# A change to a kernel

A Trainium2 kernel in raw Bass. Each change is traced through the code before it is run; then its result is given, and at the end why.

## The inputs

From the reference program:

~~~python
kernel_name = 'mk_perceiver_d2_seqx_r2_989c77'
~~~

The reference program's inputs, by name, type and shape:

~~~text
x: float32 [1, 512, 512]
ctx_1024: float32 [1, 8192, 512]
L0_xattn_W_Q: float32 [512, 512]
L0_xattn_b_Q: float32 [512]
L0_xattn_W_K: float32 [512, 512]
L0_xattn_b_K: float32 [512]
L0_xattn_W_V: float32 [512, 512]
L0_xattn_b_V: float32 [512]
L0_xattn_W_O: float32 [512, 512]
L0_xattn_b_O: float32 [512]
L0_attn_W_in: float32 [512, 512]
L0_attn_Kx: float32 [256, 1, 3]
L0_attn_Kz: float32 [256, 1, 3]
L0_attn_W_xproj: float32 [48, 256]
L0_attn_W_dt: float32 [256, 32]
L0_attn_b_dt: float32 [256]
L0_attn_A_log: float32 [256, 8]
L0_attn_D: float32 [256]
L0_attn_W_out: float32 [512, 512]
L0_ffn_wg: float32 [512, 8]
L0_ffn_W1: float32 [8, 512, 2048]
L0_ffn_b1: float32 [8, 2048]
L0_ffn_W2: float32 [8, 2048, 512]
L0_ffn_b2: float32 [8, 512]
L1_xattn_in_proj_weight: float32 [1536, 512]
L1_xattn_in_proj_bias: float32 [1536]
L1_xattn_out_w: float32 [512, 512]
L1_xattn_out_b: float32 [512]
L1_attn_Wq: float32 [512, 512]
L1_attn_Wk: float32 [512, 512]
L1_attn_Wv: float32 [512, 512]
L1_attn_Wb: float32 [512, 4]
L1_attn_conv_q: float32 [4, 512]
L1_attn_conv_k: float32 [4, 512]
L1_attn_conv_v: float32 [4, 512]
L1_attn_g_rms: float32 [128]
L1_attn_Wo: float32 [512, 512]
L1_attn_ln_g: float32 [512]
L1_attn_ln_b: float32 [512]
L1_ffn_router_w: float32 [8, 512]
L1_ffn_router_b: float32 [8]
L1_ffn_gate_w: float32 [8, 2048, 512]
L1_ffn_up_w: float32 [8, 2048, 512]
L1_ffn_down_w: float32 [8, 512, 2048]
~~~

## The kernel

This version passes the check below. Parts that the changes do not touch are left out, as marked.

~~~python
from contextlib import ExitStack
import concourse.bass as bass
from concourse import mybir
F32 = mybir.dt.float32
F32R = mybir.dt.float32r
I32 = mybir.dt.int32
U32 = mybir.dt.uint32
ALU = mybir.AluOpType
ACT = mybir.ActivationFunctionType
X = mybir.AxisListType.X
P = 128
TOK, D = 512, 512
TT, KD = TOK // P, D // P
# ... lines 14 to 17 left out
HEADS, DH = 16, 32
EPS = 1e-5
INNER, DSTATE, DTRANK = 256, 8, 32
DHEADS = 4
# ... lines 22 to 32 left out
    def up(self):
        self.total += self.unit
        return self.sem, self.unit
    def at(self, n):
        assert n > 0
        return self.sem, self.base + n * self.unit
# ... lines 39 to 41 left out
class Core:
# ... lines 43 to 46 left out
        self.psum = ctx.enter_context(nc.psum_tensor("psum", [P, 8, 512], F32))
        self.bank = [self.psum[:, b, :] for b in range(8)]
# ... lines 49 to 56 left out
    def signals(self, stage, names):
        return [self.semaphore(stage, n) for n in names.split()]
# ... lines 59 to 63 left out
        for engine in (self.pe, self.act, self.dve, self.pool, self.sp):
# ... lines 65 to 72 left out
class ProjectContext:
# ... lines 74 to 79 left out
    BESIDE = {"statistics": 9, "root": 10, "rows": 12, "turn": 16, "columns": 17, "query": (24, 28, 32, 36),
# ... lines 81 to 84 left out
        self.c, self.A, self.S, self.x, self.const, self.attention = c, A, S, x, const, attention
    def run(self):
        c, a = self.c, self.attention
        with ExitStack() as st:
# ... lines 89 to 94 left out
            self.nothing = c.sb(st, "nothing", [P, D], side="right")
            self.vrow = c.sb(st, "vrow", [P, HEADS, CHUNK // P, DH], side="right")
            self.w_high, self.w_low, self.ctx_high, self.ctx_low = c.signals(st, "w_high w_low ctx_high ctx_low")
            self.k_made, self.v_made, self.k_high, self.k_low, self.v_copied = c.signals(st, "k_made v_made k_high k_low v_copied")
            self.w_in = c.landings(st, "w_in_0 w_in_1 w_in_2 w_in_3")
            self.ctx_in, self.bias_in, self.x_in = c.landings(st, "ctx_in bias_in x_in")
            self.zeroed, = c.signals(st, "zeroed")
# ... lines 102 to 122 left out
        A, S, a = self.A, self.S, self.attention
# ... lines 124 to 182 left out
        w, cparts, bank, a = self.w, self.cparts, self.c.bank, self.attention
# ... lines 184 to 216 left out
    def on_act(self, act):
# ... lines 218 to 233 left out
        def beside(i):
            if i == self.BESIDE["root"]:
                a.norm.root_on_act(act)
            if i == self.BESIDE["columns"]:
# ... lines 238 to 246 left out
        for m in range(self.CHUNKS):
# ... lines 248 to 250 left out
            for b in range(KD):
# ... lines 252 to 255 left out
                act.activation(self.kparts[:, b, 0, :], self.c.bank[self.K_BANK + b % 2], ACT.Identity, bias=self.bk[:, l, b:b + 1]).then_inc(*self.k_high.up())
# ... lines 257 to 269 left out
    def on_dve(self, dve):
# ... lines 271 to 275 left out
        def beside(i):
# ... lines 277 to 279 left out
            if i == self.BESIDE["rows"]:
# ... lines 281 to 313 left out
class LateValues:
    ROOM, TILES, PRODUCTS = 4, CHUNK // P, 3 * KD
    def __init__(self, c, S, st, late, banks):
        self.c, self.S, self.late, self.banks = c, S, late, [c.bank[b] for b in banks]
# ... lines 318 to 321 left out
        self.made, self.copied = c.signals(st, "late_made late_copied")
    def hold_weights(self, st, side="left"):
        self.rows = self.c.sb(st, f"late_rows{self.late[0]}", [P, 2, HEADS, self.TILES, DH], side=side)
        self.w = self.c.sb(st, f"late_w{self.late[0]}", [P, 2, KD, D], F32R, side=side)
    def hold_context(self, st, side="left"):
# ... lines 327 to 334 left out
    def store(self, sp, i):
        sp.wait_ge(*self.copied.at((i + 1) * self.TILES))
        sp.dma_start(values_of_chunk(self.S, 1, ProjectContext.LATE[self.late[0] + i]), self.rows[:, i % 2].rearrange("p h t d -> p h (t d)")).then_inc(*self.out[i % 2].up())
# ... lines 338 to 351 left out
    def on_act(self, act, u):
# ... lines 353 to 356 left out
        act.copy(self.rows[:, i % 2, :, t, :], self.banks[u % 2].rearrange("p (h d) -> p h d", h=HEADS)).then_inc(*self.copied.up())
class Normalize:
    def __init__(self, c, st, x, name, banks=range(KD), left=True):
        self.c, self.x, self.left = c, x, left
        self.taken = 0 if left else TT
        self.rows = c.sb(st, name + "_rows", [P, TT, D])
        self.cols = c.sb(st, name + "_cols", [P, KD, TOK])
# ... lines 364 to 367 left out
        self.stat, self.root, self.row, self.turned, self.col = c.signals(st, f"{name}_stat {name}_root {name}_row {name}_turned {name}_col")
# ... lines 369 to 371 left out
    def statistics_on_dve(self, dve):
# ... lines 373 to 380 left out
        dve.tensor_scalar(self.std[:, :, 0], self.mv[:, :, 1], EPS, None, ALU.add).then_inc(*self.stat.up())
    def rows_on_dve(self, dve):
        dve.wait_ge(*self.root.at(1))
        dve.reciprocal(self.std[:, :, 0], self.std[:, :, 1]).then_inc(*self.stat.up())
        dve.wait_ge(*self.stat.at(self.taken + TT + 2))
        for t in range(TT):
            dve.tensor_scalar(self.rows[:, t, :], self.x[:, t, :], self.mv[:, t, 0:1], self.std[:, t, 0:1], ALU.subtract, ALU.mult).then_inc(*self.row.up())
# ... lines 388 to 390 left out
    def root_on_act(self, act):
        act.wait_ge(*self.stat.at(self.taken + TT + 1))
        act.activation(self.std[:, :, 1], self.std[:, :, 0], ACT.Sqrt).then_inc(*self.root.up())
    def columns_on_act(self, act):
        for t in range(TT):
            act.wait_ge(*self.turned.at(t + 1))
            act.copy(self.cols[:, :, t * P:(t + 1) * P], self.banks[t].rearrange("p (k n) -> p k n", k=KD)).then_inc(*self.col.up())
    def on_pe(self, pe):
        for t in range(TT):
            pe.wait_ge(*self.row.at(t + 1))
            for k in range(KD):
                last = pe.transpose(self.banks[t][:, k * P:(k + 1) * P], self.rows[:, t, k * P:(k + 1) * P], self.c.ident[:])
# ... lines 403 to 409 left out
class CrossAttention:
# ... lines 411 to 426 left out
    def __init__(self, c, A, S, x, l, late=None):
        self.c, self.A, self.S, self.x, self.l, self.late = c, A, S, x, l, late
# ... lines 429 to 445 left out
    def hold(self, st):
# ... lines 447 to 463 left out
        self.q_made, self.q_f, self.q_high, self.q_low = c.signals(st, "q_made q_f q_high q_low")
        self.first, self.first_read, self.columns, self.negated, self.ones_row = c.signals(st, "first_scores first_read maxima_columns maxima_negated ones_row")
# ... lines 466 to 469 left out
        self.norm = Normalize(c, st, self.x, f"ln_a{l}", banks, left=l == 1)
# ... lines 471 to 497 left out
    def run(self):
        c, l = self.c, self.l
        with ExitStack() as st:
# ... lines 501 to 510 left out
            self.rows = c.sb(st, f"head_rows{l}", [P, TT, D])
            self.at = c.sb(st, f"heads{l}", [P, KD, TOK])
            self.wo_in, = c.landings(st, "wo_in")
            self.second, self.second_half, self.exp, self.half = c.signals(st, "second_scores second_half exp_done exp_half")
            self.sum_pool, self.sum_dve, self.weighed, self.taken = c.signals(st, "sum_by_pool sum_by_dve block_weighed partial_taken")
            self.folded, self.inverse, self.finished, self.biased = c.signals(st, "head_folded total_inverse head_finished head_biased")
            self.at_turned, self.at_copied, self.out_made, self.out_added = c.signals(st, "at_turned at_copied out_made out_added")
# ... lines 518 to 525 left out
        for at, which in ((0, 0), (1, 1), (2, 0)):
# ... lines 527 to 531 left out
        for at, which in ((0, 0), (1, 0), (2, 1)):
# ... lines 533 to 565 left out
    def query_on_pe(self, pe, b):
# ... lines 567 to 569 left out
        linear_t(pe, self.q_banks[b], self.wq, self.norm.cols, b).then_inc(*self.q_made.up())
# ... lines 571 to 587 left out
    def ones_on_act(self, act, s, part):
        act.copy(self.ks[s][part][3 * DH:self.KROWS, :], self.c.ones[3 * DH:self.KROWS, 0:1].to_broadcast([1, self.PART])).then_inc(*self.ones_row.up())
# ... lines 590 to 624 left out
        part, at = divmod(keys, self.PART)
# ... lines 626 to 632 left out
    def first_on_dve(self, dve, k):
# ... lines 634 to 636 left out
        if i == self.UNITS - 1:
            dve.wait_ge(*self.first_read.at(k + 1))
            dve.tensor_reduce(self.col_max[:], self.maxima[:, h % 2], X, ALU.max).then_inc(*self.columns.up())
            if h > 1:
                dve.wait_ge(*self.row_in[h % 2].at(TT * (h // 2)))
            dve.wait_ge(*self.columns.at(h + 1))
            dve.tensor_scalar(self.neg_max[:, h % 2, :], self.col_max[:], -1.0, None, ALU.mult).then_inc(*self.negated.up())
    def on_pe(self, pe):
        c, ks, qs, vs, pt, bank = self.c, self.ks, self.qs, self.vs, self.pt, self.c.bank
# ... lines 646 to 709 left out
        def turn_heads(k):
            pe.wait_ge(*self.biased.at((k + 1) * HEADS // KD))
            b = k if k < self.EARLY_OUT else self.SECOND_BANK + 1
            for t in range(TT):
                last = pe.transpose(bank[b][:, t * P:(t + 1) * P], self.rows[:, t, k * P:(k + 1) * P], c.ident[:])
# ... lines 715 to 789 left out
    def on_dve(self, dve):
        bank = self.c.bank
        def finish_head(h):
            folded = bank[self.OUT_BANK][:, 0:TT * (DH + 1)].rearrange("p (t d) -> p t d", t=TT)
            dve.wait_ge(*self.folded.at(h + 1))
            dve.reciprocal(self.total[:, :, None], folded[:, :, DH:DH + 1]).then_inc(*self.inverse.up())
            dve.wait_ge(*self.inverse.at(h + 1))
            rows = self.rows[:, :, h * DH:(h + 1) * DH]
            dve.tensor_tensor(rows, folded[:, :, 0:DH], self.total[:, :, None].to_broadcast([P, TT, DH]), ALU.mult).then_inc(*self.finished.up())
# ... lines 799 to 801 left out
            dve.tensor_tensor(rows, rows, self.bv[:, None, h * DH:(h + 1) * DH].to_broadcast([P, TT, DH]), ALU.add).then_inc(*self.biased.up())
# ... lines 803 to 833 left out
class SelectiveScan:
# ... lines 835 to 838 left out
        self.c, self.A, self.S, self.x = c, A, S, x
    def run(self):
        c, CB = self.c, self.CB
        with ExitStack() as st:
# ... lines 843 to 848 left out
            self.summed = c.sb(st, "conv_sum", [P, KD, TOK])
# ... lines 850 to 865 left out
            self.edge, self.h_made, self.h_copied, self.tap, self.silued = c.signals(st, "edge h_made h_copied conv_tap silued")
            self.proj_made, self.dt_copied, self.bc_done, self.dt_made = c.signals(st, "proj_made dt_copied bc_done dt_made")
            self.soft_in, self.soft_abs, self.soft_act, self.soft_out, self.clipped = c.signals(st, "soft_in soft_abs soft_act soft_out clipped")
            self.decayed, = c.signals(st, "decayed")
            self.bc_out, self.term_in = c.landings(st, "bc_out_0 bc_out_1"), c.landings(st, "term_in_0 term_in_1")
            self.step, self.scanned, self.weighed, self.added = c.signals(st, "scan_step scanned state_weighed state_added")
            self.y_made, self.out_made, self.x_added = c.signals(st, "y_made scan_out_made scan_x_added")
# ... lines 873 to 903 left out
    def on_pe(self, pe):
        c, CB, bank = self.c, self.CB, self.c.bank
# ... lines 906 to 908 left out
        for b in range(KD):
            linear_t(pe, bank[b], self.w_in, self.norm.cols, b).then_inc(*self.h_made.up())
        pe.wait_ge(*self.chan_in.at(2))
        pe.wait_ge(*self.silued.at(CB))
# ... lines 913 to 929 left out
        pe.wait_ge(*self.silued.at(KD))
# ... lines 931 to 942 left out
    def on_act(self, act):
        c, CB, bank = self.c, self.CB, self.c.bank
        self.norm.on_act(act)
        def silu(b):
            act.wait_ge(*self.tap.at((b + 1) * self.TAPS))
            act.activation(self.conv[:, b, :], self.summed[:, b, :], ACT.Silu).then_inc(*self.silued.up())
# ... lines 949 to 957 left out
        for which in range(2):
            act.activation(self.bc[:, which, :], bank[5 + which][0:DSTATE, :], ACT.Tanh, scale=(-1.0, 1.0)[which]).then_inc(*self.bc_done.up())
        act.wait_ge(*self.soft_abs.at(1))
        act.activation(self.soft_tmp[:], self.soft_tmp[:], ACT.Exp, scale=-1.0).then_inc(*self.soft_act.up())
        act.wait_ge(*self.soft_act.at(1))
        act.activation(self.soft_tmp[:], self.soft_tmp[:], ACT.Ln, bias=1.0).then_inc(*self.soft_act.up())
        def decays(i):
            if i >= self.RING:
                act.wait_ge(*self.scanned.at(i - self.RING + 1))
            act.activation(self.decay[:, i % self.RING, :], self.delta[i % CB], ACT.Exp, scale=self.rate[:, i % CB, i // CB:i // CB + 1]).then_inc(*self.decayed.up())
# ... lines 968 to 972 left out
    def on_dve(self, dve):
        c, CB, bank, chan = self.c, self.CB, self.c.bank, self.chan
# ... lines 975 to 980 left out
        for b in range(KD):
            dve.wait_ge(*self.h_copied.at(b + 1))
            dve.tensor_scalar(self.summed[:, b, :], self.padded[:, b, 0:TOK], chan[:, b, 0:1], None, ALU.mult).then_inc(*self.tap.up())
            for j in range(1, self.TAPS):
                dve.wait_ge(*self.tap.at(self.TAPS * b + j))
                dve.scalar_tensor_tensor(self.summed[:, b, :], self.padded[:, b, j:j + TOK], chan[:, b, j:j + 1], self.summed[:, b, :], ALU.mult, ALU.add).then_inc(*self.tap.up())
# ... lines 987 to 1005 left out
        dve.wait_ge(*self.silued.at(KD))
# ... lines 1007 to 1029 left out
class Router:
    def __init__(self, c, st, l, norm, wr, br):
        n = f"route{l}_"
        self.c, self.norm, self.wr, self.br = c, norm, wr, br
# ... lines 1034 to 1040 left out
        self.scored, self.logit, self.top, self.indexed, self.hot_made = c.signals(st, f"{n}scored {n}logit {n}top {n}indexed {n}hot")
        self.chosen_made, self.counted, self.rank_made = c.signals(st, f"{n}chosen {n}counted {n}rank")
    def scores_on_pe(self, pe):
        pe.wait_ge(*self.norm.col.at(KD))
        for t in range(TT):
            for k in range(KD):
                last = pe.matmul(self.c.bank[4][:, t * EXPERTS:(t + 1) * EXPERTS], self.norm.cols[:, k, t * P:(t + 1) * P], self.wr[:, k, :], start=k == 0, stop=k == KD - 1)
# ... lines 1048 to 1057 left out
    def best_on_dve(self, dve):
# ... lines 1059 to 1069 left out
        dve.tensor_tensor(self.hot[:], self.c.iota[:, None, None, 0:EXPERTS].to_broadcast([P, TT, 2, EXPERTS]),
                          self.indexf[:, :, 0:2, None].to_broadcast([P, TT, 2, EXPERTS]), ALU.is_equal).then_inc(*self.hot_made.up())
# ... lines 1072 to 1077 left out
class Experts:
# ... lines 1079 to 1081 left out
    def __init__(self, c, A, S, x, l, out=None):
        self.c, self.A, self.S, self.x, self.l, self.out = c, A, S, x, l, out
# ... lines 1084 to 1087 left out
    def run(self):
        c, l = self.c, self.l
        with ExitStack() as st:
# ... lines 1091 to 1127 left out
            self.zeroed, self.plan, self.exped, self.slot_made, self.rows_known = c.signals(st, "zeroed plan exped slot_made rows_known")
            self.high, self.low = c.signals(st, "piece_high piece_low")
            self.x_turned, self.xg_high, self.xg_low = c.signals(st, "x_turned xg_high xg_low")
            self.used, self.silu, self.h_done, self.h_turned, self.gelu, self.ht_high, self.ht_low = c.signals(st, "piece_used silu_done h_done h_turned gelu_done ht_high ht_low")
            self.y_done, self.x_added = c.signals(st, "y_done x_added")
            self.first_ranked, self.selected = c.signals(st, "first_ranked selected")
            self.placed, self.spread_made, self.spread_turned, self.spread_copied, self.last_made = c.signals(st, "placed spread_made spread_turned spread_copied last_made")
# ... lines 1135 to 1189 left out
    def plan_top1_on_dve(self, dve):
# ... lines 1191 to 1205 left out
        dve.reciprocal(weight, total).then_inc(*plan.up())
# ... lines 1207 to 1210 left out
        dve.tensor_tensor(prod[:], hot, self.c.iota[:, None, 0:EXPERTS].to_broadcast([P, TT, EXPERTS]), ALU.mult).then_inc(*plan.up())
# ... lines 1212 to 1225 left out
    def plan_top2_on_dve(self, dve):
# ... lines 1227 to 1240 left out
        dve.reciprocal(w1, w2).then_inc(*plan.up())
# ... lines 1242 to 1259 left out
        dve.tensor_tensor(prod[:], prod[:], more[:, None, :].to_broadcast([P, TT, EXPERTS]), ALU.mult).then_inc(*plan.up())
        dve.tensor_tensor(self.chosen[:], router.rank[:], own[:, None, :].to_broadcast([P, TT, EXPERTS]), ALU.add).then_inc(*plan.up())
# ... lines 1262 to 1274 left out
        dve.tensor_tensor(self.owner[:], end[0:1, None, :].to_broadcast([1, MORE1, EXPERTS]),
                          c.iota[0:1, 0:MORE1, None].to_broadcast([1, MORE1, EXPERTS]), ALU.is_le).then_inc(*plan.up())
# ... lines 1277 to 1317 left out
    def on_pool(self, pool):
        pool.wait_ge(*self.norm.row.at(TT))
        for n in range(self.choices):
            pool.wait_ge(*self.rows_known.at(n + 1))
            for t in range(TT):
                pool.indirect_dma_start(self.S["x_slots"], bass.IndirectOffsetOnAxis(ap=self.row_of[:, n, t:t + 1], axis=0), self.norm.rows[:, t, :], None).then_inc(*self.x_sent.up())
# ... lines 1324 to 1329 left out
    def back(self, t, n):
        return (self.norm.rows[:, t, :], self.norm.cols[:, t, :])[n]
    def on_pe(self, pe):
        c, bank, ht, cut, JB = self.c, self.c.bank, self.ht, self.cut, self.JB
        def select_x():
            pe.wait_ge(*self.selected.at(TT))
            for k in range(KD):
                for t in range(TT):
                    last = pe.matmul(bank[self.X_BANK][:, k * P:(k + 1) * P], self.norm.rows[:, t, k * P:(k + 1) * P], self.select[:, t, :], start=t == 0, stop=t == TT - 1)
# ... lines 1339 to 1410 left out
        bank, JB, last_piece = self.c.bank, self.JB, self.tiles * self.pieces
# ... lines 1412 to 1461 left out
        bank, JB, last_piece = self.c.bank, self.JB, self.tiles * self.pieces
# ... lines 1463 to 1491 left out
        for g in range(self.EARLY_LOWS, self.AHEAD):
            low(g)
        x_low(0)
        for j in range(self.tiles):
            g, per = j * self.pieces + self.AHEAD, self.pieces // FB - 1
            if j + 1 == self.SPREAD_TILE:
                self.spread_last_on_dve(dve)
            for fb in range(FB):
                for i in range(per):
                    low(g + per * fb + i)
                leave_hidden(j, fb)
                if fb:
                    leave_turned(j, fb - 1)
            for db in range(FB):
                low(g + self.pieces - FB + db)
                if db == 0:
                    leave_turned(j, FB - 1)
                if db == 1 and j + 1 < self.tiles:
                    x_low(j + 1)
            if not self.two:
                if j > 1:
                    dve.wait_ge(*self.y_out[j % 2].at(j // 2))
                if j + 1 == self.tiles:
                    add_back()
                dve.wait_ge(*self.used.at((j + 1) * self.pieces))
                dve.wait_ge(*self.bias2_in[j % 2].at(j // 2 + 1))
                dve.tensor_tensor(self.yrow[:, j % 2, :], bank[self.OUT_BANK], self.bias2[:, j % 2, :], ALU.add).then_inc(*self.y_done.up())
        if self.two:
            add_back()
        for t in range(TT):
            dve.wait_ge(*self.last_made.at(t + 1))
            dve.wait_ge(*self.x_added.at((t + 1) * self.choices))
            dve.tensor_tensor(self.x[:, t, :], self.x[:, t, :], bank[t], ALU.add).then_inc(*self.x_added.up())
            if not self.two:
                dve.wait_ge(*self.x_added.at(TT * self.choices + t + 1))
                leave_statistics(self.c, dve, self.x, t)
def over_heads(mask):
    return mask[:, None, :].to_broadcast([P, DHEADS, P])
def heads_of(bank):
    return bank.rearrange("p (h n) -> p h n", h=DHEADS)
def flat(a):
    return a.rearrange("p h n -> p (h n)")
class DeltaRule:
    STEPS = (LEVELS - 1) * TT
    def __init__(self, c, A, x):
        self.c, self.A, self.x = c, A, x
    def run(self):
        c = self.c
        with ExitStack() as st:
            self.w = [c.sb(st, "dw_" + n, [P, KD, D]) for n in "qkvo"]
            self.wb = c.sb(st, "dw_b", [P, KD, DHEADS])
            self.taps = c.sb(st, "taps", [P, 3, KD, CONV])
            self.g_rms = c.sb(st, "g_rms", [P, 1])
            self.ln = c.sb(st, "ln_gb", [P, 2, D])
            self.padded = c.sb(st, "dpadded", [P, 2, TOK + CONV - 1])
            self.feat = [c.sb(st, "feat_" + n, [P, DHEADS, TOK]) for n in "qkv"]
            self.conv = c.sb(st, "dconv", [P, 2, TOK])
            self.square = c.sb(st, "dsquare", [P, 2, TOK])
            self.beta = c.sb(st, "beta", [P, TT, DHEADS])
            self.lengths = c.sb(st, "lengths", [P, 2 * DHEADS * TT])
            self.diag = c.sb(st, "diag", [P, 2, TT, P])
            self.below, self.below_t, self.inv, self.inv_t, self.qk, self.vrow, self.krow = (
                c.sb(st, n, [P, TT, DHEADS, P]) for n in ("d_below", "d_below_t", "d_inv", "d_inv_t", "d_qk", "d_vrow", "d_krow"))
            self.prod = c.sb(st, "d_prod", [P, 2, DHEADS, P])
            self.state = c.sb(st, "d_state", [P, 2, DHEADS, P])
            self.rhs = c.sb(st, "d_rhs", [P, DHEADS, P])
            self.u = c.sb(st, "d_u", [P, 2, DHEADS, P])
            self.o = c.sb(st, "d_o", [P, TT, DHEADS, P])
            self.rms = c.sb(st, "d_rms_of", [P, 2, TT, DHEADS])
            self.stats = c.sb(st, "y_stats", [P, TT, 6])
            self.mv = c.sb(st, "y_mv", [P, TT, 2])
            self.std = c.sb(st, "y_std", [P, TT, 2])
            self.norm = Normalize(c, st, self.x, "ln_d")
            self.w_in = c.landings(st, "dq_in dk_in dv_in do_in")
            self.small_in, = c.landings(st, "small_in")
            self.zeroed, self.x_biased, self.made, self.copied, self.tap, self.silued = c.signals(st, "zeroed x_biased feat_made feat_copied d_tap d_silued")
            self.squared, self.summed, self.beta_made, self.beta_done = c.signals(st, "squared summed beta_made beta_done")
            self.length, self.rooted, self.diag_made, self.spread, self.unit = c.signals(st, "length rooted diag_made length_spread unit")
            self.gram_made, self.below_done, self.qk_made, self.qk_done = c.signals(st, "gram_made below_done qk_made qk_done")
            self.v_turned, self.v_done, self.k_turned, self.k_done, self.b_turned, self.b_done = c.signals(st, "v_turned v_done k_turned k_done b_turned b_done")
# ... lines 1572 to 1578 stand in the diff
            self.features_on_act(c.act)
            self.features_on_pe(c.pe)
            self.features_on_pool(c.pool)
            self.inverse_on_dve(c.dve)
            self.inverse_on_act(c.act)
            self.inverse_on_pe(c.pe)
            self.inverse_on_pool(c.pool)
            self.chunks_on_dve(c.dve)
            self.chunks_on_act(c.act)
            self.chunks_on_pe(c.pe)
            self.chunks_on_pool(c.pool)
            self.output_on_pe(c.pe)
            self.output_on_act(c.act)
            self.output_on_dve(c.dve)
            c.barrier()
    def loads(self, sp):
        for to, n, landed in zip(self.w, "qkvo", self.w_in):
            sp.dma_start(to[:], self.A["d_w" + n]).then_inc(*landed.up())
        sp.dma_start(self.taps[:], self.A["d_taps"]).then_inc(*self.small_in.up())
        sp.dma_start(self.wb[:], self.A["d_wb"]).then_inc(*self.small_in.up())
        sp.dma_start(self.g_rms[:], self.A["d_rms"]).then_inc(*self.small_in.up())
        sp.dma_start(self.ln[:, 0, :], self.A["d_lng"].partition_broadcast(P)).then_inc(*self.small_in.up())
        sp.dma_start(self.ln[:, 1, :], self.A["d_lnb"].partition_broadcast(P)).then_inc(*self.small_in.up())
    def four(self, pe, bank, lhs, rhs):
        for h in range(DHEADS):
            last = pe.matmul(bank[:, h * P:(h + 1) * P], lhs(h), rhs(h), start=True, stop=True)
        return last
    def four_transposes(self, pe, bank, of):
        for h in range(DHEADS):
            last = pe.transpose(bank[:, h * P:(h + 1) * P], of(h), self.c.ident[:])
        return last
    def features_on_pe(self, pe):
        bank, cols = self.c.bank, self.norm.cols
        def sum_squares(n):
            pe.wait_ge(*self.squared.at(n + 1))
            for t in range(TT):
                last = pe.matmul(bank[4][:, n * TT + t:n * TT + t + 1], self.square[:, n % 2, t * P:(t + 1) * P], self.c.ones[:, 0:1], start=True, stop=True)
            last.then_inc(*self.summed.up())
        self.norm.on_pe(pe)
        pe.wait_ge(*self.norm.col.at(KD))
        for n in range(3 * DHEADS):
            if n % DHEADS == 0:
                pe.wait_ge(*self.w_in[n // DHEADS].at(1))
            if n > 1:
                pe.wait_ge(*self.copied.at(n - 1))
            linear_t(pe, bank[n % 2], self.w[n // DHEADS], cols, n % DHEADS).then_inc(*self.made.up())
            if 2 < n < 2 * DHEADS + 3:
                sum_squares(n - 3)
        pe.wait_ge(*self.small_in.at(5))
        for t in range(TT):
            for k in range(KD):
                last = pe.matmul(bank[5][:, t * DHEADS:(t + 1) * DHEADS], cols[:, k, t * P:(t + 1) * P], self.wb[:, k, :], start=k == 0, stop=k == KD - 1)
        last.then_inc(*self.beta_made.up())
        for m in range(2 * DHEADS):
            pe.wait_ge(*self.diag_made.at(m + 1))
            if m > 1:
                pe.wait_ge(*self.unit.at(m - 1))
            pe.matmul(bank[6 + m % 2], self.c.ones[:], self.diag[:, m % 2].rearrange("p t n -> p (t n)"), start=True, stop=True).then_inc(*self.spread.up())
    def features_on_act(self, act):
        bank = self.c.bank
        def silu(n):
            act.wait_ge(*self.tap.at(CONV * (n + 1)))
            act.activation(self.feat[n // DHEADS][:, n % DHEADS, :], self.conv[:, n % 2, :], ACT.Silu).then_inc(*self.silued.up())
        act.wait_ge(*self.zeroed.at(1))
        self.norm.on_act(act)
        for n in range(3 * DHEADS):
            act.wait_ge(*self.made.at(n + 1))
            if n > 1:
                act.wait_ge(*self.tap.at(CONV * (n - 1)))
            act.copy(self.padded[:, n % 2, CONV - 1:], bank[n % 2]).then_inc(*self.copied.up())
            if n:
                silu(n - 1)
        silu(3 * DHEADS - 1)
        act.wait_ge(*self.beta_made.at(1))
        act.activation(self.beta[:], bank[5][:, 0:TT * DHEADS].rearrange("p (t h) -> p t h", t=TT), ACT.Sigmoid).then_inc(*self.beta_done.up())
        act.wait_ge(*self.length.at(1))
        act.activation(self.lengths[:], self.lengths[:], ACT.Sqrt).then_inc(*self.rooted.up())
    def features_on_dve(self, dve):
        bank, taps = self.c.bank, self.taps
        dve.memset(self.padded[:, :, 0:CONV - 1], 0.0).then_inc(*self.zeroed.up())
        self.norm.on_dve(dve)
        dve.wait_ge(*self.small_in.at(5))
        for n in range(3 * DHEADS):
            i, b, r = n // DHEADS, n % DHEADS, n % 2
            dve.wait_ge(*self.copied.at(n + 1))
            if n > 1:
                dve.wait_ge(*self.silued.at(n - 1))
            dve.tensor_scalar(self.conv[:, r, :], self.padded[:, r, 0:TOK], taps[:, i, b, 0:1], None, ALU.mult).then_inc(*self.tap.up())
            for j in range(1, CONV):
                dve.wait_ge(*self.tap.at(CONV * n + j))
                dve.scalar_tensor_tensor(self.conv[:, r, :], self.padded[:, r, j:j + TOK], taps[:, i, b, j:j + 1], self.conv[:, r, :], ALU.mult, ALU.add).then_inc(*self.tap.up())
        dve.wait_ge(*self.summed.at(2 * DHEADS))
        dve.tensor_scalar(self.lengths[:], bank[4][:, 0:2 * DHEADS * TT], 1e-6, None, ALU.add).then_inc(*self.length.up())
        dve.wait_ge(*self.rooted.at(1))
        dve.reciprocal(self.lengths[:], self.lengths[:]).then_inc(*self.length.up())
        for m, n in enumerate([*range(DHEADS, 2 * DHEADS), *range(DHEADS)]):
            of = self.feat[n // DHEADS][:, n % DHEADS, :]
            dve.wait_ge(*self.spread.at(m + 1))
            dve.tensor_tensor(of, of, bank[6 + m % 2], ALU.mult).then_inc(*self.unit.up())
    def features_on_pool(self, pool):
        pool.wait_ge(*self.norm.row.at(TT))
        pool.wait_ge(*self.small_in.at(5))
        for t in range(TT):
            pool.tensor_tensor(self.x[:, t, :], self.x[:, t, :], self.ln[:, 1, :], ALU.add).then_inc(*self.x_biased.up())
        for n in range(2 * DHEADS):
            of = self.feat[n // DHEADS][:, n % DHEADS, :]
            pool.wait_ge(*self.silued.at(n + 1))
            if n > 1:
                pool.wait_ge(*self.summed.at(n - 1))
            pool.tensor_tensor(self.square[:, n % 2, :], of, of, ALU.mult).then_inc(*self.squared.up())
        pool.wait_ge(*self.length.at(2))
        for m, n in enumerate([*range(DHEADS, 2 * DHEADS), *range(DHEADS)]):
            if m > 1:
                pool.wait_ge(*self.spread.at(m - 1))
            pool.tensor_tensor(self.diag[:, m % 2], self.c.ident[:, None, :].to_broadcast([P, TT, P]),
                               self.lengths[:, n * TT:(n + 1) * TT, None].to_broadcast([P, TT, P]), ALU.mult).then_inc(*self.diag_made.up())
    def inverse_on_pe(self, pe):
        c, bank = self.c, self.c.bank
        q, k, v = self.feat
        def gram(t):
            at = slice(t * P, (t + 1) * P)
            if t > 1:
                pe.wait_ge(*self.below_done.at(DHEADS * (t - 1)))
            self.four(pe, bank[t % 2], lambda h: k[:, h, at], lambda h: k[:, h, at]).then_inc(*self.gram_made.up())
        pe.wait_ge(*self.silued.at(3 * DHEADS))
        pe.wait_ge(*self.unit.at(DHEADS))
        gram(0)
        gram(1)
        for t in range(TT):
            at = slice(t * P, (t + 1) * P)
            if t:
                pe.wait_ge(*self.qk_done.at(t))
                pe.wait_ge(*self.k_done.at(t))
            else:
                pe.wait_ge(*self.unit.at(2 * DHEADS))
            self.four(pe, bank[2], lambda h: k[:, h, at], lambda h: q[:, h, at]).then_inc(*self.qk_made.up())
            self.four_transposes(pe, bank[3], lambda h: v[:, h, at]).then_inc(*self.v_turned.up())
            self.four_transposes(pe, bank[4], lambda h: k[:, h, at]).then_inc(*self.k_turned.up())
            pe.wait_ge(*self.below_done.at(DHEADS * (t + 1)))
            if t > 1:
                pe.wait_ge(*self.b_done.at(t - 1))
            self.four_transposes(pe, bank[5 + t % 2], lambda h: self.below[:, t, h, :]).then_inc(*self.b_turned.up())
            if t + 2 < TT:
                gram(t + 2)
        def first_product(i):
            t = i % TT
            pe.wait_ge(*self.masked.at(i + 1))
            if i < TT:
                pe.wait_ge(*self.inv_begun.at(2 * (t + 1)))
                pe.wait_ge(*self.inv_t_begun.at(2 * (t + 1)))
            else:
                pe.wait_ge(*self.inv_done.at(i - TT + 1))
                pe.wait_ge(*self.inv_t_done.at(i - TT + 1))
            if i > 1:
                pe.wait_ge(*self.first_copied.at(i - 1))
            self.four(pe, bank[i % 2], lambda h: self.diag[:, i % 2, h, :], lambda h: self.inv[:, t, h, :]).then_inc(*self.first.up())
        def second_products(i):
            t, r, b = i % TT, i % 2, 2 + 2 * (i % 3)
            pe.wait_ge(*self.first_copied.at(i + 1))
            if i < 3:
                pe.wait_ge(*self.k_done.at(TT))
                pe.wait_ge(*self.b_done.at(TT))
                pe.wait_ge(*self.qk_done.at(TT))
            else:
                pe.wait_ge(*self.inv_t_done.at(i - 2))
            last = self.four(pe, bank[b + 1], lambda h: self.prod[:, r, h, :], lambda h: self.inv_t[:, t, h, :])
            if i < self.STEPS - TT:
                last = self.four(pe, bank[b], lambda h: self.inv_t[:, t, h, :], lambda h: self.prod[:, r, h, :])
            last.then_inc(*self.second.up())
        first_product(0)
        for i in range(1, self.STEPS):
            first_product(i)
            second_products(i - 1)
        second_products(self.STEPS - 1)
    def inverse_on_act(self, act):
        bank = self.c.bank
        for t in range(TT):
            act.wait_ge(*self.v_turned.at(t + 1))
            act.copy(flat(self.vrow[:, t]), bank[3]).then_inc(*self.v_done.up())
            act.wait_ge(*self.k_turned.at(t + 1))
# ... lines 1759 to 1764 left out
    def inverse_on_dve(self, dve):
        c, bank = self.c, self.c.bank
# ... lines 1767 to 1773 left out
        for t in range(TT):
            dve.wait_ge(*self.qk_made.at(t + 1))
            dve.tensor_tensor(self.qk[:, t], heads_of(bank[2]), over_heads(c.upto), ALU.mult).then_inc(*self.qk_done.up())
# ... lines 1777 to 1786 left out
        def subtract_products(i):
# ... lines 1788 to 1794 left out
            if i < self.STEPS - TT:
                dve.tensor_tensor(self.inv[:, t], self.inv[:, t], heads_of(bank[b]), ALU.subtract).then_inc(*self.inv_done.up())
            dve.tensor_tensor(self.inv_t[:, t], self.inv_t[:, t], heads_of(bank[b + 1]), ALU.subtract).then_inc(*self.inv_t_done.up())
        mask_level(0)
        mask_level(1)
        for i in range(1, self.STEPS):
            if i + 1 < self.STEPS:
                mask_level(i + 1)
            subtract_products(i - 1)
        subtract_products(self.STEPS - 1)
    def inverse_on_pool(self, pool):
        for t in range(TT):
            pool.wait_ge(*self.below_done.at(DHEADS * (t + 1)))
            pool.tensor_tensor(self.inv[:, t], self.below[:, t], over_heads(self.c.level0), ALU.mult).then_inc(*self.inv_begun.up())
            pool.wait_ge(*self.inv_begun.at(2 * t + 1))
            pool.tensor_tensor(self.inv[:, t], over_heads(self.c.ident), self.inv[:, t], ALU.subtract).then_inc(*self.inv_begun.up())
    def chunks_on_pe(self, pe):
        bank = self.c.bank
        q, k, v = self.feat
        def chunk_output(t):
            at, b = slice(t * P, (t + 1) * P), bank[4 + t % 2]
            if t > 1:
                pe.wait_ge(*self.o_done.at(t - 1))
            for h in range(DHEADS):
                pe.matmul(b[:, h * P:(h + 1) * P], q[:, h, at], self.state[:, t % 2, h, :], start=True, stop=False)
                last = pe.matmul(b[:, h * P:(h + 1) * P], self.qk[:, t, h, :], self.u[:, t % 2, h, :], start=False, stop=True)
            last.then_inc(*self.o_made.up())
        for t in range(TT):
            at, s = slice(t * P, (t + 1) * P), t % 2
            pe.wait_ge(*self.state_done.at(t + 1))
            self.four(pe, bank[0], lambda h: k[:, h, at], lambda h: self.state[:, s, h, :]).then_inc(*self.ks_made.up())
            if t:
                chunk_output(t - 1)
            pe.wait_ge(*self.rhs_done.at(2 * (t + 1)))
            pe.wait_ge(*self.inv_t_done.at(self.STEPS - TT + t + 1))
            self.four(pe, bank[1], lambda h: self.inv_t[:, t, h, :], lambda h: self.rhs[:, h, :]).then_inc(*self.u_made.up())
            pe.wait_ge(*self.u_done.at(t + 1))
            if t + 1 < TT:
                self.four(pe, bank[2], lambda h: self.krow[:, t, h, :], lambda h: self.u[:, s, h, :]).then_inc(*self.kv_made.up())
        chunk_output(TT - 1)
    def chunks_on_act(self, act):
        bank = self.c.bank
# ... lines 1837 to 1853 stand in the diff
            dve.wait_ge(*self.ks_made.at(t + 1))
            dve.wait_ge(*self.v_done.at(t + 1))
            dve.tensor_tensor(self.rhs[:], self.vrow[:, t], heads_of(bank[0]), ALU.subtract).then_inc(*self.rhs_done.up())
            dve.wait_ge(*self.rhs_done.at(2 * t + 1))
            dve.tensor_tensor(self.rhs[:], self.rhs[:], self.beta[:, t, :, None].to_broadcast([P, DHEADS, P]), ALU.mult).then_inc(*self.rhs_done.up())
            if t + 1 < TT:
                dve.wait_ge(*self.kv_made.at(t + 1))
                dve.wait_ge(*self.state_done.at(t + 1))
# ... lines 1862 to 1868 stand in the diff
            pool.tensor_tensor(self.qk[:, t], self.o[:, t], self.o[:, t], ALU.mult).then_inc(*self.o_squared.up())
    def output_on_pe(self, pe):
        bank, cols = self.c.bank, self.norm.cols
        pe.wait_ge(*self.w_in[3].at(1))
        for t in range(TT):
            pe.wait_ge(*self.scaled.at(t + 1))
            self.four_transposes(pe, bank[4 + t], lambda h: self.o[:, t, h, :]).then_inc(*self.o_turned.up())
        for t in range(TT):
            pe.wait_ge(*self.columns.at(t + 1))
            for h in range(DHEADS):
# ... lines 1879 to 1886 stand in the diff
            act.activation(self.norm.cols[:, :, t * P:(t + 1) * P], heads_of(self.c.bank[4 + t]), ACT.Identity, scale=self.g_rms[:, 0:1]).then_inc(*self.columns.up())
        for t in range(TT):
# ... lines 1889 to 1902 stand in the diff
            dve.tensor_tensor(y[:, t, :], y[:, t, :], self.c.bank[t], ALU.add).then_inc(*self.y_step.up())
            dve.wait_ge(*self.y_step.at(5 * t + 1))
            dve.bn_stats(self.stats[:, t, :], y[:, t, :]).then_inc(*self.y_step.up())
            dve.wait_ge(*self.y_step.at(5 * t + 2))
            dve.bn_aggr(self.mv[:, t, :], self.stats[:, t, :]).then_inc(*self.y_step.up())
            dve.wait_ge(*self.y_step.at(5 * t + 3))
            dve.tensor_scalar(self.std[:, t, 0:1], self.mv[:, t, 1:2], EPS, None, ALU.add).then_inc(*self.y_step.up())
            dve.scalar_tensor_tensor(y[:, t, :], y[:, t, :], self.mv[:, t, 0:1], ln[:, 0, :], ALU.subtract, ALU.mult).then_inc(*self.y_norm.up())
            dve.wait_ge(*self.y_root.at(t + 1))
            dve.reciprocal(self.std[:, t, 0:1], self.std[:, t, 1:2]).then_inc(*self.y_step.up())
            dve.wait_ge(*self.y_step.at(5 * t + 5))
            dve.wait_ge(*self.y_norm.at(2 * t + 1))
            dve.scalar_tensor_tensor(x[:, t, :], y[:, t, :], self.std[:, t, 0:1], x[:, t, :], ALU.mult, ALU.add).then_inc(*self.y_norm.up())
            dve.wait_ge(*self.y_norm.at(2 * t + 2))
            leave_statistics(self.c, dve, x, t)
def perceiver(nc, A, out):
    with ExitStack() as ctx:
        c = Core(nc, ctx)
        scratch = {
            "k": nc.dram_tensor("k_parts", [2, 2, D, KEYS], F32, kind="Internal").ap(),
            "v": nc.dram_tensor("v_heads", [2, HEADS, P, KT, DH], F32, kind="Internal").ap(),
            "x_slots": nc.dram_tensor("x_slots", [TILES1 * P, D], F32, kind="Internal").ap(),
            "y_slots": nc.dram_tensor("y_slots", [TILES1 * P, D], F32, kind="Internal").ap(),
            "late_context": nc.dram_tensor("late_context", [len(ProjectContext.LATE) * (CHUNK // P), P, 2 * KD * P], F32, kind="Internal").ap(),
            "late_weights": nc.dram_tensor("late_weights", [2, P, KD * D], F32, kind="Internal").ap(),
            "bc": nc.dram_tensor("bc_rows", [2, DSTATE, TOK], F32, kind="Internal").ap(),
            "q": nc.dram_tensor("q_parts", [2, 2, D, TOK], F32, kind="Internal").ap(),
        }
        x = c.sb(ctx, "x_rows", [P, TT, D])
        c.row_stats = c.sb(ctx, "row_stats", [P, TT, 6])
        const = c.sb(ctx, "constants", [P, CONST_COLS])
        c.ident, c.ones, c.iota, c.upto, c.lower, c.level0, c.fold, c.spare = (
            const[:, CONST_AT[n][0]:CONST_AT[n][1]] for n in ("ident", "ones", "iota", "upto", "lower", "level0", "fold", "spare"))
        c.level_t = [const[:, CONST_AT["level_t"][0] + k * P:CONST_AT["level_t"][0] + (k + 1) * P] for k in range(LEVELS)]
        with ExitStack() as st:
            attention = CrossAttention(c, A, scratch, x, 0)
            attention.hold(st)
            ProjectContext(c, A, scratch, x, const, attention).run()
            attention.run()
        SelectiveScan(c, A, scratch, x).run()
        Experts(c, A, scratch, x, 0).run()
        with ExitStack() as st:
# ... lines 1945 to 1970 left out
def arrange(np, x, ctx_1024, **w):
    def rows(a, k=None):
# ... lines 1973 to 1982 left out
    A = {
# ... lines 1984 to 1986 left out
        "wq": np.stack([rows(w["L0_xattn_W_Q"]), rows(ipw[0:D].T)]),
        "wk": np.stack([rows(w["L0_xattn_W_K"]), rows(ipw[D:2 * D].T)]),
        "wv": np.stack([rows(w["L0_xattn_W_V"]), rows(ipw[2 * D:].T)]),
        "wo": np.stack([rows(w["L0_xattn_W_O"]), rows(w["L1_xattn_out_w"].T)]),
# ... lines 1991 to 1994 left out
        "w_in": rows(w["L0_attn_W_in"].T),
        "w_out": rows(w["L0_attn_W_out"].T),
        "w_xproj": rows(w["L0_attn_W_xproj"].T),
        "w_dt": w["L0_attn_W_dt"].T,
        "chan": np.concatenate([
            rows(np.concatenate([w["L0_attn_Kx"], w["L0_attn_Kz"]]).reshape(D, 3)),
            rows(np.concatenate([w["L0_attn_b_dt"]] * 2).reshape(D, 1)),
            rows(np.concatenate([w["L0_attn_D"]] * 2).reshape(D, 1)),
            rows(np.concatenate([w["L0_attn_A_log"]] * 2))], 2),
        "moe0_router": rows(w["L0_ffn_wg"]),
# ... lines 2005 to 2007 left out
        "d_wq": rows(w["L1_attn_Wq"]), "d_wk": rows(w["L1_attn_Wk"]), "d_wv": rows(w["L1_attn_Wv"]),
        "d_wo": rows(w["L1_attn_Wo"]), "d_wb": rows(w["L1_attn_Wb"]),
        "d_taps": np.stack([rows(w["L1_attn_conv_" + n].T) for n in "qkv"], 1),
        "d_rms": w["L1_attn_g_rms"].reshape(P, 1),
        "d_lng": w["L1_attn_ln_g"], "d_lnb": w["L1_attn_ln_b"],
        "moe1_router": rows(w["L1_ffn_router_w"].T),
# ... lines 2014 to 2028 left out
~~~

## The check

Each version is built for the chip and then run in the instruction-level simulator with its race detector on. The run must end, and the outputs must be finite and agree with the reference within bounds. A version can fail by a data race, a semaphore race, a deadlock, NaN or inf, wrong values, a read of memory that it has not written, or a refusal by the build. The simulator fills memory that was never written with NaN and refuses most reads of bytes that still belong to an earlier tile.

## Change 1, to the kernel above

~~~diff
--- before.py
+++ after.py
@@ -1572,7 +1572,7 @@
             self.inv_begun, self.inv_t_begun, self.masked, self.first = c.signals(st, "inv_begun inv_t_begun masked first_product")
             self.first_copied, self.second, self.inv_done, self.inv_t_done = c.signals(st, "first_copied second_product inv_done inv_t_done")
             self.ks_made, self.rhs_done, self.u_made, self.u_done, self.kv_made, self.state_done = c.signals(st, "ks_made rhs_done u_made u_done kv_made state_done")
-            self.o_made, self.o_done, self.o_squared, self.rms_step, self.rms_root = c.signals(st, "o_made o_done o_squared rms_step rms_root")
+            self.o_made, self.o_done, self.o_squared, self.rms_step, self.rms_root, self.rms_inverse = c.signals(st, "o_made o_done o_squared rms_step rms_root rms_inverse")
             self.scaled, self.o_turned, self.columns, self.y_made, self.y_step, self.y_root, self.y_norm = c.signals(st, "scaled o_turned o_columns y_made y_step y_root y_norm")
             self.loads(c.sp)
             self.features_on_dve(c.dve)
@@ -1837,17 +1837,31 @@
         def chunk_output(t):
             act.wait_ge(*self.o_made.at(t + 1))
             act.copy(flat(self.o[:, t]), bank[4 + t % 2]).then_inc(*self.o_done.up())
+        def root(t):
+            act.wait_ge(*self.rms_step.at(2 * t + 2))
+            act.activation(self.rms[:, 1, t], self.rms[:, 0, t], ACT.Sqrt).then_inc(*self.rms_root.up())
         for t in range(TT):
             if t:
                 chunk_output(t - 1)
             act.wait_ge(*self.u_made.at(t + 1))
             act.copy(flat(self.u[:, t % 2]), bank[1]).then_inc(*self.u_done.up())
+            if t > 1:
+                root(t - 2)
         chunk_output(TT - 1)
+        root(TT - 2)
+        root(TT - 1)
     def chunks_on_dve(self, dve):
         bank = self.c.bank
         def mean_square(t):
             dve.wait_ge(*self.o_squared.at(t + 1))
             dve.tensor_reduce(self.rms[:, 0, t], self.qk[:, t], X, ALU.add).then_inc(*self.rms_step.up())
+            dve.wait_ge(*self.rms_step.at(2 * t + 1))
+            dve.tensor_scalar(self.rms[:, 0, t], self.rms[:, 0, t], 1.0 / P, EPS, ALU.mult, ALU.add).then_inc(*self.rms_step.up())
+        def scale(t):
+            dve.wait_ge(*self.rms_root.at(t + 1))
+            dve.reciprocal(self.rms[:, 0, t], self.rms[:, 1, t]).then_inc(*self.rms_inverse.up())
+            dve.wait_ge(*self.rms_inverse.at(t + 1))
+            dve.tensor_tensor(self.o[:, t], self.o[:, t], self.rms[:, 0, t, :, None].to_broadcast([P, DHEADS, P]), ALU.mult).then_inc(*self.scaled.up())
         dve.memset(flat(self.state[:, 0]), 0.0).then_inc(*self.state_done.up())
         for t in range(TT):
             s = t % 2
@@ -1862,7 +1876,12 @@
                 dve.tensor_tensor(self.state[:, 1 - s], self.state[:, s], heads_of(bank[2]), ALU.add).then_inc(*self.state_done.up())
             if t:
                 mean_square(t - 1)
+            if t > 2:
+                scale(t - 3)
+        scale(TT - 3)
+        scale(TT - 2)
         mean_square(TT - 1)
+        scale(TT - 1)
     def chunks_on_pool(self, pool):
         for t in range(TT):
             pool.wait_ge(*self.o_done.at(t + 1))
@@ -1879,8 +1898,6 @@
                 last = pe.matmul(bank[t], cols[:, h, t * P:(t + 1) * P], self.w[3][:, h, :], start=h == 0, stop=h == DHEADS - 1)
             last.then_inc(*self.y_made.up())
     def output_on_act(self, act):
-        act.wait_ge(*self.rms_step.at(TT + 1))
-        act.activation(self.rms[:, 1], self.rms[:, 0], ACT.Sqrt).then_inc(*self.rms_root.up())
         act.wait_ge(*self.small_in.at(5))
         for t in range(TT):
             act.wait_ge(*self.o_turned.at(t + 1))
@@ -1889,14 +1906,7 @@
             act.wait_ge(*self.y_step.at(5 * t + 4))
             act.activation(self.std[:, t, 1:2], self.std[:, t, 0:1], ACT.Sqrt).then_inc(*self.y_root.up())
     def output_on_dve(self, dve):
-        rms, y, x, ln = self.rms, self.norm.rows, self.x, self.ln
-        dve.wait_ge(*self.rms_step.at(TT))
-        dve.tensor_scalar(rms[:, 0], rms[:, 0], 1.0 / P, EPS, ALU.mult, ALU.add).then_inc(*self.rms_step.up())
-        dve.wait_ge(*self.rms_root.at(1))
-        dve.reciprocal(rms[:, 0], rms[:, 1]).then_inc(*self.rms_step.up())
-        dve.wait_ge(*self.rms_step.at(TT + 2))
-        for t in range(TT):
-            dve.tensor_tensor(self.o[:, t], self.o[:, t], rms[:, 0, t, :, None].to_broadcast([P, DHEADS, P]), ALU.mult).then_inc(*self.scaled.up())
+        y, x, ln = self.norm.rows, self.x, self.ln
         dve.wait_ge(*self.x_biased.at(TT))
         for t in range(TT):
             dve.wait_ge(*self.y_made.at(t + 1))
~~~

### Trace

1. The hunks, in diff order.
 - Signals: `rms_inverse` is added to the `c.signals` call.
 - `chunks_on_act`: adds `root(t)`, which waits `rms_step.at(2 * t + 2)`, reads `rms[:, 0, t]`, writes `rms[:, 1, t]` and increments `rms_root`. It is placed after the `u` copy for t > 1, then twice at the end.
 - `chunks_on_dve`, functions: `mean_square` gains a `tensor_scalar` in place on `rms[:, 0, t]` (two `rms_step` per t). New `scale(t)` does a reciprocal and multiplies `o[:, t]` in place, incrementing `scaled`.
 - `chunks_on_dve`, placement: `scale(t - 3)` in the loop, then `scale(1)`, `scale(2)`, `mean_square(3)`, `scale(3)`.
 - `output_on_act`: the whole-tile square root and its wait `rms_step.at(TT + 1)` go.
 - `output_on_dve`: the whole-tile scaling goes, with waits `rms_step.at(TT)`, `rms_root.at(1)` and `rms_step.at(TT + 2)`.

2. Signals. `rms_inverse` is created beside the others and used only by DVE in `scale`: one increment per t, waits at 1 to 4. The allocator for semaphores lies in left-out lines, so its headroom cannot be counted; one more name gives no printed reason for a refusal.

3. `rms_step` counts. `mean_square(0)` raises it to 1, waits `at(1)`, and raises it to 2. `mean_square(2)` goes to 5, waits `at(5)`, then 6. `mean_square(3)` goes to 7, waits `at(7)`, then 8. ACT's `root(t)` waits 2, 4, 6, 8. Only DVE increments it, and each second increment follows a wait for the first. Could a later reduce supply an earlier count? `mean_square(1)` issues after `mean_square(0)`'s `tensor_scalar` with no wait on `rms_step` 2 itself. The reduce of t = 1 could only be mistaken for it if DVE completed out of order; the Trainium skill states the VectorE queue is strict FIFO. Values stay unambiguous.

4. Operands and bytes. `rms[:, 0, t]` is [P, DHEADS], fp32 in SBUF: written by the reduce, waited for, scaled, then read by ACT behind `at(2 * t + 2)`. The reciprocal overwrites it behind `rms_root.at(t + 1)`, so ACT has finished reading. The multiply waits `rms_inverse.at(t + 1)`. The broadcast `rms[:, 0, t, :, None]` has the shape of `o[:, t]`, [P, 4, 128]. All first reads follow their writes.

5. In-place write of `o[:, t]`. Can Pool still be squaring it? `pool.tensor_tensor(self.qk[:, t], self.o[:, t], self.o[:, t], ALU.mult).then_inc(*self.o_squared.up())` is waited for in `mean_square(t)`, which precedes `rms_root` t + 1, which `scale(t)` waits for. Pool has read it and ACT has written it by then. That access closes.

6. Cycle search.
 - ACT order: u0; o0, u1; o1, u2, root0; o2, u3, root1; o3, root2, root3.
 - DVE order: the t = 1 body then ms0; the t = 2 body then ms1; the t = 3 body, ms2, sc0; then sc1, sc2, ms3, sc3.
 - `root(0)` sits behind u2, which needs `rhs_done` 6 from DVE's t = 2 body, already past ms0.
 - `root(1)` follows u3, which needs DVE's t = 3 body, past ms1.
 - ms2 needs o2, ahead of u3 on ACT; PE issues `chunk_output(2)` before its t = 3 `rhs_done` wait, so o2 is available.
 - sc1 needs root1, available after u3. sc2 needs root2, behind o3, which PE makes after `u_done` 4 without DVE. ms3 needs o3 squared, then root3, then sc3.
 - No cycle appears.

7. What the removed block ordered. Formerly no `scaled` could occur before `rms_step.at(TT)`, hence after all four mean squares, four `o_squared` and four `o_done`. So a wait on `scaled.at(1)` also meant ACT had copied every chunk output out of PSUM. Now `scaled` rises per t, so its consumer on PE needs tracing: `pe.wait_ge(*self.scaled.at(t + 1))` followed by `self.four_transposes(pe, bank[4 + t], lambda h: self.o[:, t, h, :])`. The transposes write banks 4, 5, 6, 7. `chunk_output(t)` writes `bank[4 + t % 2]`: banks 4, 5, 4, 5, and ACT reads the same banks in `act.copy(flat(self.o[:, t]), bank[4 + t % 2])`.

8. Bank 4, t = 0. Its last earlier use is chunk 2, copied by ACT with `o_done` 3. Does `scaled` 1 imply that copy? DVE issues `scale(0)` after `mean_square(2)`, whose `o_squared.at(3)` wait requires Pool to have waited `o_done.at(3)`. DVE's wait holds its stream, so `scaled` 1 follows the copy. Bank 4 is ordered.

9. Bank 5, t = 1. Its last earlier use is chunk 3: `chunk_output(TT - 1)` on PE writes bank 5, raises `o_made` to 4, and ACT then copies bank 5 with `o_done` 4. PE continues into `output_on_pe`, whose waits are `w_in[3].at(1)`, `scaled.at(1)`, then `scaled.at(2)`. Does `scaled` 2 imply `o_done` 4?
 - `scale(1)` waits `rms_root.at(2)`. That is `root(1)`, which ACT issues inside its loop at t = 3, before `chunk_output(TT - 1)`.
 - Everything DVE has issued by then reaches only `mean_square(2)`, thus `o_done` 3. `mean_square(3)`, the first DVE instruction behind `o_squared.at(4)`, stands after `scale(1)` and `scale(2)`.
 - Within PE's own chunk code, `chunk_output(3)` waits only `o_done.at(2)`, and no other wait on `o_done` 4 is printed in PE's remaining path.
 So nothing orders PE's transposes into bank 5 after ACT's read of chunk 3 from bank 5. PE program order covers only the two PE writes. The Trainium skill's PSUM page says that TensorE writing a bank and quadrant while ScalarE reads it is a collision, which must be guarded by semaphore; here the same bytes are overwritten as well.

10. Banks 6 and 7. `scaled` 3 follows `root(2)`, after `chunk_output(3)` on ACT. These banks last held inverse products, whose DVE reads end before `inv_t_done.at(self.STEPS)`, waited by PE in the last chunk. They are ordered. The `bank[t]` matmuls on 0 to 3 stay behind `columns`, and the printed chunk waits (`rhs_done`, `u_done`, `state_done`) close banks 0, 1 and 2.

11. Weighing. Counts, operands and the cycle search close. The unordered pair on bank 5, PE's transposes of `o[:, 1]` against ACT's copy of chunk 3, exists on every schedule as a missing ordering edge, whether or not the times overlap. If the overwrite came early, chunk 3 would also be wrong, but the race detector should report the pair first. The forecast is a data race on PSUM bank 5.

Verdict before the run: it fails with a data race (chance of passing: 4 in 100).

### Result

The version failed with a data race.

~~~text
PsumBankConflict: PSUM bank conflict (core 0): PE WRITE(psum) and the earlier Activation READ(psum) both use PSUM bank 5, partitions 0-31, and nothing orders them: the earlier instruction is Activation instruction #2208 and engine PE is only synchronized with Activation instructions through #2207.
Prior Instruction I-31321 : ACT TensorCopy wait:S[o_made_79]>=4 out=[dt.float32@d_o_set+1536:[[2048, 128], [1, 512]]] in=[dt.float32@psum_set+2560:[[4096, 128], [1, 512]]]  update:S[o_done_80]++1
Current Instruction I-31435 :  PE Matmult wait:S[scaled_85]>=2 out=[dt.float32@psum_set+2560:[[4096, 128], [1, 128]]] in=[dt.float32@constants_set:[[1701, 128], [1, 128]], dt.float32@d_o_set+512:[[2048, 128], [1, 128]]] start_tensor_calc=True stop_tensor_calc=True is_transpose=True tile_size=(128, 128) tile_position=(0, 0) 
~~~

## Trying a fix

Step 9 found it: psum_set+2560 is bank 5, instruction #2208 is ACT's copy of chunk 3 into d_o_set+1536, and I-31435 transposes d_o_set+512 behind scaled_85>=2 alone. PE needs o_done 4 before that write; a wait at t = 1 leaves bank 4's transposes early.

~~~diff
--- before.py
+++ after.py
@@ -1892,4 +1892,6 @@
         for t in range(TT):
             pe.wait_ge(*self.scaled.at(t + 1))
+            if t == 1:
+                pe.wait_ge(*self.o_done.at(TT))
             self.four_transposes(pe, bank[4 + t], lambda h: self.o[:, t, h, :]).then_inc(*self.o_turned.up())
         for t in range(TT):
~~~

The added wait puts the bank 5 transposes after ACT's copy of chunk 3. It cannot close a cycle: that copy needs only o_made 4, which PE has already issued, and ACT's earlier u3 and root(1). o_done ends at exactly TT, so the count is reachable. Banks 4, 6 and 7 are ordered by other waits. The remaining risk is a second pair hidden behind this one, but the per-t rms bytes and counts trace clean, so a pass is expected. Chance of passing: 93 in 100.

The patched version passed the check.

The pass confirms that a wait for `o_done` 4 before the t = 1 transposes closes the bank 5 fault and adds no deadlock; the patched version was not run on a chip. It cures the fault and keeps the per-t scaling. It gives up only the overlap of those transposes with ACT's last chunk copy, which bank 5 forbids. The order could also be made on DVE: with `mean_square(TT - 1)` placed before `scale(TT - 3)`, `scaled` 2 would follow `o_done` 4. That version was not run.

## Why change 1 failed

The deciding rule is the message's: a PE write to a PSUM bank has to be ordered after another engine's earlier read of it. The Trainium skill's PSUM page backs it: the chip does not arbitrate. Before the change, scaling came only after all four mean squares, so `scaled` 1 implied `o_done` 4. A chip would be harmed if the two overlap, or if the transpose lands before the copy; neither was run.

The trace in hindsight. Step 9 decided it, and the message names exactly that pair and bank. Step 8's clearance of bank 4 is supported: the report comes first at `scaled` 2, after the bank 4 transposes, and the patched version passed with no wait added at t = 0. Step 2 left semaphore headroom open because the allocator is left out; the build got through, which settles it. Steps 3 to 6 and step 10 hold: the patched version keeps the counts, the in-place writes, the order of the engines and banks 6 and 7 as the change set them.

To carry over. When a wait for all tiles is split into one per tile, list the PSUM banks and other buffers its consumer writes and check, for each tile, that the new smaller count, or another wait, still follows the last access to them by another engine.
